# First tile: new places in the Vector and Tensor streams for the layer-0 norm (squares, partition sum, normalisation, features)

A Trainium2 kernel in raw Bass, reviewed for correctness before it was run.

## The reference

~~~python
import numpy as np
import jax
import jax.numpy as jnp
def _softmax(x, axis=-1):
    return jax.nn.softmax(x, axis=axis)
def _gelu(x):
    return jax.nn.gelu(x, approximate=True)
def _silu(x):
    return jax.nn.silu(x)
def _sigmoid(x):
    return jax.nn.sigmoid(x)
def _layernorm(x, axis=-1, eps=1e-05):
    m = jnp.mean(x, axis=axis, keepdims=True)
    v = jnp.var(x, axis=axis, keepdims=True)
    return (x - m) / jnp.sqrt(v + eps)
def _scatter_add(tgt, idx, src, axis=0):
    return tgt.at[idx].add(src)
def _segment_sum(src, seg, n):
    return jax.ops.segment_sum(src, seg, n)
kernel_name = 'mk_dlrm_tower_d1_rec_r8_4e91fe'
def setup_inputs(seed: int=0):
    np.random.seed(seed)
    _w = jnp.asarray
    def _rec_inputs():
        import jax
        import jax.numpy as jnp
        _tk = jax.random.key(seed)
        dense_ctx = jax.random.normal(jax.random.fold_in(_tk, 190), (512, 16), jnp.float32)
        ids = jnp.stack([jax.random.randint(jax.random.fold_in(_tk, 200 + f), (512,), 0, v, jnp.int32) for f, v in enumerate([125000, 1250, 1000, 1000, 1250, 12500, 12500, 1250, 1000, 1250, 1000, 1000, 1000, 12500, 12500, 1000, 1000, 1250, 12500, 125000, 1250, 1250, 12500, 12500, 125000, 1000, 1000, 1250, 12500, 125000, 1250, 1250, 12500, 125000, 125000, 12500, 125000, 125000, 1000])], axis=1)
        tbl_0 = 0.05 * jax.random.normal(jax.random.fold_in(_tk, 500 + 0), (125000, 16), jnp.float32)
        tbl_1 = 0.05 * jax.random.normal(jax.random.fold_in(_tk, 500 + 1), (1250, 16), jnp.float32)
        tbl_2 = 0.05 * jax.random.normal(jax.random.fold_in(_tk, 500 + 2), (1000, 16), jnp.float32)
        tbl_3 = 0.05 * jax.random.normal(jax.random.fold_in(_tk, 500 + 3), (1000, 16), jnp.float32)
        tbl_4 = 0.05 * jax.random.normal(jax.random.fold_in(_tk, 500 + 4), (1250, 16), jnp.float32)
        tbl_5 = 0.05 * jax.random.normal(jax.random.fold_in(_tk, 500 + 5), (12500, 16), jnp.float32)
        tbl_6 = 0.05 * jax.random.normal(jax.random.fold_in(_tk, 500 + 6), (12500, 16), jnp.float32)
        tbl_7 = 0.05 * jax.random.normal(jax.random.fold_in(_tk, 500 + 7), (1250, 16), jnp.float32)
        tbl_8 = 0.05 * jax.random.normal(jax.random.fold_in(_tk, 500 + 8), (1000, 16), jnp.float32)
        tbl_9 = 0.05 * jax.random.normal(jax.random.fold_in(_tk, 500 + 9), (1250, 16), jnp.float32)
        tbl_10 = 0.05 * jax.random.normal(jax.random.fold_in(_tk, 500 + 10), (1000, 16), jnp.float32)
        tbl_11 = 0.05 * jax.random.normal(jax.random.fold_in(_tk, 500 + 11), (1000, 16), jnp.float32)
        tbl_12 = 0.05 * jax.random.normal(jax.random.fold_in(_tk, 500 + 12), (1000, 16), jnp.float32)
        tbl_13 = 0.05 * jax.random.normal(jax.random.fold_in(_tk, 500 + 13), (12500, 16), jnp.float32)
        tbl_14 = 0.05 * jax.random.normal(jax.random.fold_in(_tk, 500 + 14), (12500, 16), jnp.float32)
        tbl_15 = 0.05 * jax.random.normal(jax.random.fold_in(_tk, 500 + 15), (1000, 16), jnp.float32)
        tbl_16 = 0.05 * jax.random.normal(jax.random.fold_in(_tk, 500 + 16), (1000, 16), jnp.float32)
        tbl_17 = 0.05 * jax.random.normal(jax.random.fold_in(_tk, 500 + 17), (1250, 16), jnp.float32)
        tbl_18 = 0.05 * jax.random.normal(jax.random.fold_in(_tk, 500 + 18), (12500, 16), jnp.float32)
        tbl_19 = 0.05 * jax.random.normal(jax.random.fold_in(_tk, 500 + 19), (125000, 16), jnp.float32)
        tbl_20 = 0.05 * jax.random.normal(jax.random.fold_in(_tk, 500 + 20), (1250, 16), jnp.float32)
        tbl_21 = 0.05 * jax.random.normal(jax.random.fold_in(_tk, 500 + 21), (1250, 16), jnp.float32)
        tbl_22 = 0.05 * jax.random.normal(jax.random.fold_in(_tk, 500 + 22), (12500, 16), jnp.float32)
        tbl_23 = 0.05 * jax.random.normal(jax.random.fold_in(_tk, 500 + 23), (12500, 16), jnp.float32)
        tbl_24 = 0.05 * jax.random.normal(jax.random.fold_in(_tk, 500 + 24), (125000, 16), jnp.float32)
        tbl_25 = 0.05 * jax.random.normal(jax.random.fold_in(_tk, 500 + 25), (1000, 16), jnp.float32)
        tbl_26 = 0.05 * jax.random.normal(jax.random.fold_in(_tk, 500 + 26), (1000, 16), jnp.float32)
        tbl_27 = 0.05 * jax.random.normal(jax.random.fold_in(_tk, 500 + 27), (1250, 16), jnp.float32)
        tbl_28 = 0.05 * jax.random.normal(jax.random.fold_in(_tk, 500 + 28), (12500, 16), jnp.float32)
        tbl_29 = 0.05 * jax.random.normal(jax.random.fold_in(_tk, 500 + 29), (125000, 16), jnp.float32)
        tbl_30 = 0.05 * jax.random.normal(jax.random.fold_in(_tk, 500 + 30), (1250, 16), jnp.float32)
        tbl_31 = 0.05 * jax.random.normal(jax.random.fold_in(_tk, 500 + 31), (1250, 16), jnp.float32)
        tbl_32 = 0.05 * jax.random.normal(jax.random.fold_in(_tk, 500 + 32), (12500, 16), jnp.float32)
        tbl_33 = 0.05 * jax.random.normal(jax.random.fold_in(_tk, 500 + 33), (125000, 16), jnp.float32)
        tbl_34 = 0.05 * jax.random.normal(jax.random.fold_in(_tk, 500 + 34), (125000, 16), jnp.float32)
        tbl_35 = 0.05 * jax.random.normal(jax.random.fold_in(_tk, 500 + 35), (12500, 16), jnp.float32)
        tbl_36 = 0.05 * jax.random.normal(jax.random.fold_in(_tk, 500 + 36), (125000, 16), jnp.float32)
        tbl_37 = 0.05 * jax.random.normal(jax.random.fold_in(_tk, 500 + 37), (125000, 16), jnp.float32)
        tbl_38 = 0.05 * jax.random.normal(jax.random.fold_in(_tk, 500 + 38), (1000, 16), jnp.float32)
        _rk = jax.random.fold_in(_tk, 7)
        W_top1 = 0.05 * jax.random.normal(jax.random.fold_in(_tk, 801), (400, 512), jnp.float32)
        W_top2 = 0.0441942 * jax.random.normal(jax.random.fold_in(_tk, 802), (512, 256), jnp.float32)
        W_top3 = 0.0625 * jax.random.normal(jax.random.fold_in(_tk, 803), (256, 1), jnp.float32)
        b_top1 = jnp.zeros((512,), jnp.float32)
        b_top2 = jnp.zeros((256,), jnp.float32)
        return (dense_ctx, ids, tbl_0, tbl_1, tbl_2, tbl_3, tbl_4, tbl_5, tbl_6, tbl_7, tbl_8, tbl_9, tbl_10, tbl_11, tbl_12, tbl_13, tbl_14, tbl_15, tbl_16, tbl_17, tbl_18, tbl_19, tbl_20, tbl_21, tbl_22, tbl_23, tbl_24, tbl_25, tbl_26, tbl_27, tbl_28, tbl_29, tbl_30, tbl_31, tbl_32, tbl_33, tbl_34, tbl_35, tbl_36, tbl_37, tbl_38, W_top1, b_top1, W_top2, b_top2, W_top3)
    dense_ctx, ids, tbl_0, tbl_1, tbl_2, tbl_3, tbl_4, tbl_5, tbl_6, tbl_7, tbl_8, tbl_9, tbl_10, tbl_11, tbl_12, tbl_13, tbl_14, tbl_15, tbl_16, tbl_17, tbl_18, tbl_19, tbl_20, tbl_21, tbl_22, tbl_23, tbl_24, tbl_25, tbl_26, tbl_27, tbl_28, tbl_29, tbl_30, tbl_31, tbl_32, tbl_33, tbl_34, tbl_35, tbl_36, tbl_37, tbl_38, W_top1, b_top1, W_top2, b_top2, W_top3 = _rec_inputs()
    def _L0_rec_setup():
        import jax, jax.numpy as jnp
        import numpy as np
        M_FIELDS = 39
        EMB_D = 16
        UNITS = [128, 128, 128]
        BATCH = 256
        def _cin_forward(x, ws, bs):
            b, m, D = x.shape
            prev = x
            logit = []
            for k in range(len(ws)):
                h = prev.shape[1]
                z = jnp.einsum('bmd,bhd->bdmh', x, prev).reshape(b, D, m * h)
                t = jnp.einsum('bdc,co->bdo', z, ws[k]) + bs[k]
                t = jnp.transpose(t, (0, 2, 1))
                norm = jnp.sqrt(jnp.sum(t * t, axis=(-2, -1), keepdims=True))
                t = t / norm
                logit.append(t)
                prev = t
            return jnp.sum(jnp.concatenate(logit, axis=1), axis=-1)
        key = jax.random.key(seed)
        ks = jax.random.split(key, 4)
        x = jax.random.normal(ks[0], (BATCH, M_FIELDS, EMB_D), dtype=jnp.float32)
        w0 = jax.random.normal(ks[1], (M_FIELDS * M_FIELDS, UNITS[0]), dtype=jnp.float32) * 0.05
        w1 = jax.random.normal(ks[2], (UNITS[0] * M_FIELDS, UNITS[1]), dtype=jnp.float32) * 0.05
        w2 = jax.random.normal(ks[3], (UNITS[1] * M_FIELDS, UNITS[2]), dtype=jnp.float32) * 0.05
        b0 = jnp.zeros((UNITS[0],), dtype=jnp.float32)
        b1 = jnp.zeros((UNITS[1],), dtype=jnp.float32)
        b2 = jnp.zeros((UNITS[2],), dtype=jnp.float32)
        return {'x': x, 'w0': w0, 'w1': w1, 'w2': w2, 'b0': b0, 'b1': b1, 'b2': b2}
    _L0_rec_all = _L0_rec_setup()
    _L0_rec_in = {k: v for k, v in _L0_rec_all.items() if k in ('w0', 'w1', 'w2', 'b0', 'b1', 'b2')}
    del _L0_rec_all
    return {'dense_ctx': dense_ctx, 'ids': ids, 'tbl_0': tbl_0, 'tbl_1': tbl_1, 'tbl_2': tbl_2, 'tbl_3': tbl_3, 'tbl_4': tbl_4, 'tbl_5': tbl_5, 'tbl_6': tbl_6, 'tbl_7': tbl_7, 'tbl_8': tbl_8, 'tbl_9': tbl_9, 'tbl_10': tbl_10, 'tbl_11': tbl_11, 'tbl_12': tbl_12, 'tbl_13': tbl_13, 'tbl_14': tbl_14, 'tbl_15': tbl_15, 'tbl_16': tbl_16, 'tbl_17': tbl_17, 'tbl_18': tbl_18, 'tbl_19': tbl_19, 'tbl_20': tbl_20, 'tbl_21': tbl_21, 'tbl_22': tbl_22, 'tbl_23': tbl_23, 'tbl_24': tbl_24, 'tbl_25': tbl_25, 'tbl_26': tbl_26, 'tbl_27': tbl_27, 'tbl_28': tbl_28, 'tbl_29': tbl_29, 'tbl_30': tbl_30, 'tbl_31': tbl_31, 'tbl_32': tbl_32, 'tbl_33': tbl_33, 'tbl_34': tbl_34, 'tbl_35': tbl_35, 'tbl_36': tbl_36, 'tbl_37': tbl_37, 'tbl_38': tbl_38, 'W_top1': W_top1, 'b_top1': b_top1, 'W_top2': W_top2, 'b_top2': b_top2, 'W_top3': W_top3, 'L0_rec_w0': _L0_rec_in['w0'], 'L0_rec_w1': _L0_rec_in['w1'], 'L0_rec_w2': _L0_rec_in['w2'], 'L0_rec_b0': _L0_rec_in['b0'], 'L0_rec_b1': _L0_rec_in['b1'], 'L0_rec_b2': _L0_rec_in['b2']}
def reference(dense_ctx, ids, tbl_0, tbl_1, tbl_2, tbl_3, tbl_4, tbl_5, tbl_6, tbl_7, tbl_8, tbl_9, tbl_10, tbl_11, tbl_12, tbl_13, tbl_14, tbl_15, tbl_16, tbl_17, tbl_18, tbl_19, tbl_20, tbl_21, tbl_22, tbl_23, tbl_24, tbl_25, tbl_26, tbl_27, tbl_28, tbl_29, tbl_30, tbl_31, tbl_32, tbl_33, tbl_34, tbl_35, tbl_36, tbl_37, tbl_38, W_top1, b_top1, W_top2, b_top2, W_top3, L0_rec_w0, L0_rec_w1, L0_rec_w2, L0_rec_b0, L0_rec_b1, L0_rec_b2):
    import jax
    import jax.numpy as jnp
    def _L0_rec_ref(x, w0, w1, w2, b0, b1, b2):
        import jax, jax.numpy as jnp
        import numpy as np
        M_FIELDS = 39
        EMB_D = 16
        UNITS = [128, 128, 128]
        BATCH = 256
        def _cin_forward(x, ws, bs):
            b, m, D = x.shape
            prev = x
            logit = []
            for k in range(len(ws)):
                h = prev.shape[1]
                z = jnp.einsum('bmd,bhd->bdmh', x, prev).reshape(b, D, m * h)
                t = jnp.einsum('bdc,co->bdo', z, ws[k]) + bs[k]
                t = jnp.transpose(t, (0, 2, 1))
                norm = jnp.sqrt(jnp.sum(t * t, axis=(-2, -1), keepdims=True))
                t = t / norm
                logit.append(t)
                prev = t
            return jnp.sum(jnp.concatenate(logit, axis=1), axis=-1)
        return _cin_forward(x, [w0, w1, w2], [b0, b1, b2])
    e = jnp.stack([tbl_0[ids[:, 0]], tbl_1[ids[:, 1]], tbl_2[ids[:, 2]], tbl_3[ids[:, 3]], tbl_4[ids[:, 4]], tbl_5[ids[:, 5]], tbl_6[ids[:, 6]], tbl_7[ids[:, 7]], tbl_8[ids[:, 8]], tbl_9[ids[:, 9]], tbl_10[ids[:, 10]], tbl_11[ids[:, 11]], tbl_12[ids[:, 12]], tbl_13[ids[:, 13]], tbl_14[ids[:, 14]], tbl_15[ids[:, 15]], tbl_16[ids[:, 16]], tbl_17[ids[:, 17]], tbl_18[ids[:, 18]], tbl_19[ids[:, 19]], tbl_20[ids[:, 20]], tbl_21[ids[:, 21]], tbl_22[ids[:, 22]], tbl_23[ids[:, 23]], tbl_24[ids[:, 24]], tbl_25[ids[:, 25]], tbl_26[ids[:, 26]], tbl_27[ids[:, 27]], tbl_28[ids[:, 28]], tbl_29[ids[:, 29]], tbl_30[ids[:, 30]], tbl_31[ids[:, 31]], tbl_32[ids[:, 32]], tbl_33[ids[:, 33]], tbl_34[ids[:, 34]], tbl_35[ids[:, 35]], tbl_36[ids[:, 36]], tbl_37[ids[:, 37]], tbl_38[ids[:, 38]]], axis=1)
    z = _L0_rec_ref(e, L0_rec_w0, L0_rec_w1, L0_rec_w2, L0_rec_b0, L0_rec_b1, L0_rec_b2)
    z = z.reshape(z.shape[0], -1)
    h = jnp.concatenate([z, dense_ctx], axis=1)
    h = jnp.maximum(h @ W_top1 + b_top1, 0.0)
    h = jnp.maximum(h @ W_top2 + b_top2, 0.0)
    y = h @ W_top3
    return y
_drawn_inputs = setup_inputs
def setup_inputs(seed=0):
    import zlib
    import numpy as np
    out = dict(_drawn_inputs(seed))
    spreads = {'b_top1': (0.0, 0.1),
     'b_top2': (0.0, 0.1),
     'L0_rec_b0': (0.0, 0.1),
     'L0_rec_b1': (0.0, 0.1),
     'L0_rec_b2': (0.0, 0.1)}
    factors = {'tbl_0': 8.0,
     'tbl_1': 8.0,
     'tbl_2': 8.0,
     'tbl_3': 8.0,
     'tbl_4': 8.0,
     'tbl_5': 8.0,
     'tbl_6': 8.0,
     'tbl_7': 8.0,
     'tbl_8': 8.0,
     'tbl_9': 8.0,
     'tbl_10': 8.0,
     'tbl_11': 8.0,
     'tbl_12': 8.0,
     'tbl_13': 8.0,
     'tbl_14': 8.0,
     'tbl_15': 8.0,
     'tbl_16': 8.0,
     'tbl_17': 8.0,
     'tbl_18': 8.0,
     'tbl_19': 8.0,
     'tbl_20': 8.0,
     'tbl_21': 8.0,
     'tbl_22': 8.0,
     'tbl_23': 8.0,
     'tbl_24': 8.0,
     'tbl_25': 8.0,
     'tbl_26': 8.0,
     'tbl_27': 8.0,
     'tbl_28': 8.0,
     'tbl_29': 8.0,
     'tbl_30': 8.0,
     'tbl_31': 8.0,
     'tbl_32': 8.0,
     'tbl_33': 8.0,
     'tbl_34': 8.0,
     'tbl_35': 8.0,
     'tbl_36': 8.0,
     'tbl_37': 8.0,
     'tbl_38': 8.0,
     'L0_rec_w0': 5.899,
     'L0_rec_w1': 8.0,
     'L0_rec_w2': 8.0}
    for name, (base, spread) in spreads.items():
        noise = np.random.default_rng([zlib.crc32(name.encode()), seed]).standard_normal(out[name].shape)
        drawn = base * np.exp(spread * noise) if base else spread * noise
        out[name] = jnp.asarray(drawn.astype(out[name].dtype))
    for name, factor in factors.items():
        out[name] = (out[name] * factor).astype(out[name].dtype)
    return out
~~~

## The kernel before

This version passed the check below.

Parts that the change does not touch are left out, as marked.

~~~python
from contextlib import ExitStack
import concourse.bass as bass
from concourse import mybir
ALU = mybir.AluOpType
ACT = mybir.ActivationFunctionType
F32 = mybir.dt.float32
I32 = mybir.dt.int32
AX_X = mybir.AxisListType.X
P = 128
BATCH = 512
FIELDS = 39
EMB = 16
UNITS = 128
LAYERS = 3
TILE_B = 32
TILES = BATCH // TILE_B
N = TILE_B * EMB
H = N // 2
GROUP = P // TILE_B
GROUPS = -(-FIELDS // GROUP)
LAST_GROUP = FIELDS - GROUP * (GROUPS - 1)
SHIFTS = FIELDS // 2 + 1
PER_STEP = 3
STEPS0 = -(-SHIFTS // PER_STEP)
WIDE = FIELDS * PER_STEP
XT_ROWS = FIELDS + STEPS0 * PER_STEP - 1
LOADS0 = [(0, 2), (2, 4), (4, 6), (6, 7)]
PAIRS = 14
PAIR_GROUPS = -(-PAIRS // GROUP)
PLAIN_IN = [2, 0, 3, 0, 0, 0, 0, 3, 0, 0, 3]
# ... lines 31 to 41 left out
CHUNKS = chunks()
NCH = len(CHUNKS)
XB_ROW = [sum(n for _, _, n in CHUNKS[:c]) for c in range(NCH + 1)]
def chunk_of(row):
    return next(c for c in range(NCH) if XB_ROW[c + 1] > row)
PADS_AT = next(c for c in range(chunk_of(4), NCH) if CHUNKS[c][0] == "P")
FIRST_P = PLAIN_IN.index(0)
LAST_P = NCH - 1 - PLAIN_IN[::-1].index(0)
NP = PAIRS // 2
GATHERS_AFTER = {(1, LAST_P): (0, 7), (2, 6): (7, 8), (2, LAST_P): (8, 10)}
STEPS = 2 * NCH
PAIR_CHUNKS = [(k, c) for k in (1, 2) for c in range(NCH) if CHUNKS[c][0] == "P"]
# ... lines 54 to 56 left out
RING = 14
RING_AT = [1, 3, 7, 10, 1, 5, 10, 0, 4, 8, 5, 1, 3, 7, 10, 0, 5, 9, 0, 3, 7, 11]
def ring_back(s):
    n = CHUNKS[s % NCH][2]
    for d in range(1, STEPS + 1):
        r = (s - d) % STEPS
        if RING_AT[r] < RING_AT[s] + n and RING_AT[s] < RING_AT[r] + CHUNKS[r % NCH][2]:
            return d
RING_BACK = [ring_back(s) for s in range(STEPS)]
SUM_SLOTS = 2
QUADS = [q for q in ((0, PAIRS // GROUP, GROUP), (PAIRS // GROUP, 1, PAIRS % GROUP)) if q[2]]
LEFT, RIGHT = slice(0, UNITS // 2), slice(UNITS // 2, UNITS)
N1, N2 = slice(0, H), slice(H, N)
PIECE = 3
TOP1, TOP2 = 512, 256
DENSE = 16
DENSE_AT = 32
Y_AT = 32
def build(nc, ids_in, base_in, masks_in, table, xt, xq, dense_t, w0a, w0b, w1, w2, b0, b1, b2,
          wt1, bt1, wt2, bt2, wt3, out):
    ctx = ExitStack()
    with ctx:
        def sb(name, shape, dt=F32):
            return ctx.enter_context(nc.sbuf_tensor(name, shape, dt))
        def pb(name):
            return ctx.enter_context(nc.psum_tensor(name, [P, N], F32))
        def sem(name):
            return ctx.enter_context(nc.semaphore(name))
# ... lines 85 to 144 left out
        xr_loaded = [sem(f"xr_loaded{g}") for g in range(len(LOADS0))]
        xb_loaded = [sem(f"xb_loaded{c}") for c in range(NCH)]
        z0_ready = sem("z0_ready")
        z_ready, z_used = sem("z_ready"), sem("z_used")
# ... lines 149 to 165 left out
        def at_first(i):
            return isinstance(i, int) and i == 0
        def chunks_to(i, k, c):
            return STEPS * i + (k - 1) * NCH + c + 1
        def mix_no(i, k):
            return 2 * i + k - 1
# ... lines 172 to 206 left out
        def _(pool):
# ... lines 208 to 240 left out
            def pair_sums(i, k, c):
                p = CHUNKS[c][1]
                at = RING_AT[(k - 1) * NCH + c]
                n = (k - 1) * NP + p
                b11, t3 = z[:, at:at + 2, N1], z[:, at:at + 2, N2]
# ... lines 246 to 256 left out
            def tile(i, mix=True, gathers=True, last=False):
                for k in (1, 2):
                    for c in range(NCH):
                        if CHUNKS[c][0] == "D":
                            continue
                        pair_sums(i, k, c)
                        if k == 1 and c == FIRST_P and mix:
                            mix_rows(i + 1)
                        if gathers and (k, c) in GATHERS_AFTER:
                            gather(i + 2, range(*GATHERS_AFTER[k, c]))
                        if k == 2 and c == PADS_AT and last:
                            nc.gpsimd.memset(xb[:, 3:5, :], 0.0).then_inc(pads_ready, 1)
            gather(0, range(GROUPS))
# ... lines 270 to 278 left out
        def _(sp):
# ... lines 280 to 316 left out
            for g in range(len(LOADS0)):
                sp.wait_ge(xr_loaded[g], 16)
            for c in range(NCH):
                load_chunk(0, c)
                if c == NCH // 2:
                    write_rows(sp, 1)
            sp.wait_ge(xt_written, 96)
# ... lines 324 to 326 left out
            def load_fields(i):
                sp.wait_ge(xq_written, 16 * (i + 1))
                for c in range(NCH):
                    sp.wait_ge(z_ready, chunks_to(i - 1, 2, c))
                    load_chunk(i, c)
# ... lines 332 to 355 left out
        def _(act):
# ... lines 357 to 374 left out
            def copy_x(i):
                act.wait_ge(x3_loaded, 16 * (i + 1))
                if isinstance(i, int) and i == 1:
                    act.wait_ge(feat_ready, 1)
                else:
                    act.wait_ge(z_ready, STEPS * (i - 1))
                nc.scalar.copy(t_ps[1][0:WIDE, :], x3[:, :]).then_inc(x3_copied, 1)
            def copy_b11(i, k):
                for c in range(NCH):
                    if (k, c) in T2_LATER:
                        act.wait_ge(z_ready, chunks_to(i, k, c))
                        if not at_first(i) or t2_count(0, k, c) > 1:
                            act.wait_ge(vector_t2, t2_count(i, k, c) - 1)
                        at = RING_AT[(k - 1) * NCH + c]
                        nc.scalar.copy(b11_ps[k].rearrange("p (r n) -> p r n", r=2), z[:, at:at + 2, N1]
                                       ).then_inc(b11_copied, 1)
            def carry(i, k):
                n = mix_no(i, k)
                act.wait_ge(z_used, chunks_to(i, k, LAST_P))
                if not (at_first(i) and k == 1):
                    act.wait_ge(v_step, 5 * n)
                    act.wait_ge(v_used, n)
                nc.scalar.copy(cross[RIGHT, N2], mix_ps[LEFT, N2]).then_inc(cross_ready, 1)
                nc.scalar.copy(p7_ps[RIGHT, N2], mix_ps[LEFT, N1]).then_inc(cross_ready, 1)
                act.wait_ge(v_step, 5 * n + 2)
                nc.scalar.copy(cross[LEFT, N1], cross[RIGHT, N2]).then_inc(u2_ready, 1)
                nc.scalar.copy(v[LEFT, N1], mix_ps[RIGHT, N1]).then_inc(p1_ready, 1)
            def evacuate1(i, last=False):
                if not last:
                    act.wait_ge(z0_ready, len(LOADS0) * (i + 2))
                if at_first(i):
                    act.wait_ge(scaled1_ready, 1)
                    nc.scalar.activation(t_ps[1][:, :], raw12[:, :], ACT.Identity, bias=bias[:, 1:2]).then_inc(t1_ready, 1)
                    nc.scalar.activation(sq[:, 1, :], raw12[:, :], ACT.Square, bias=bias[:, 1:2]).then_inc(sq_ready[1], 1)
                    nc.scalar.activation(raw12[:, :], raw12[:, :], ACT.Identity, bias=bias[:, 1:2]).then_inc(raw1_ready, 1)
                    return
                act.wait_ge(v_used, mix_no(i, 1) + 1)
                nc.scalar.copy(t_ps[1][:, :], raw12[:, :]).then_inc(t1_ready, 1)
                act.wait_ge(ssum_ready[2], i)
                nc.scalar.activation(sq[:, 1, :], raw12[:, :], ACT.Square).then_inc(sq_ready[1], 1)
            def evacuate2(i):
                act.wait_ge(scaled_ready, i + 1)
                act.wait_ge(ssum_ready[1], i + 1)
                nc.scalar.activation(sq[:, 1, :], raw12[:, :], ACT.Square, bias=bias[:, 2:3]).then_inc(sq_ready[2], 1)
                nc.scalar.activation(raw12[:, :], raw12[:, :], ACT.Identity,
                                     bias=bias[:, 2:3]).then_inc(raw_ready[2], 1)
            def square_root(event, k0, k1):
                act.wait_ge(nrm_ready, event + 1)
                nc.scalar.activation(root[:, k0:k1, :], nrm[:, k0:k1, :], ACT.Sqrt).then_inc(root_ready, 1)
            def tile(i, first=False, last=False):
                if not first:
                    carry(i - 1, 2)
                    evacuate2(i - 1)
                copy_b11(i, 1)
                if not last:
                    copy_x(i + 1)
                carry(i, 1)
                evacuate1(i, last)
                if not last:
                    evacuate0(i + 1)
                copy_b11(i, 2)
                square_root(i + 1, *layers_of(first, last))
            evacuate0(0)
            square_root(0, 0, 1)
            tile(0, first=True)
            with act.Fori(1, TILES - 1) as i:
                tile(i)
            act.dma_start(bt1_sb[:, :], bt1.rearrange("(k p) -> p k", p=P),
                          allow_slow_non_contiguous=True).then_inc(small_loaded, 16)
            act.dma_start(bt2_sb[:, :], bt2.rearrange("(k p) -> p k", p=P),
                          allow_slow_non_contiguous=True).then_inc(small_loaded, 16)
            act.dma_start(wt3_sb[:, :], wt3.rearrange("(k p) a -> p (k a)", p=P),
                          allow_slow_non_contiguous=True).then_inc(small_loaded, 16)
            tile(TILES - 1, last=True)
            carry(TILES - 1, 2)
            evacuate2(TILES - 1)
            square_root(TILES + 1, 2, 3)
            act.wait_ge(small_loaded, 13 * 16)
            for j in range(TOP1 // P):
                act.wait_ge(h1_acc, j + 1)
                nc.scalar.activation(h1[:, j, :], h1_ps[j][:, :], ACT.Relu,
                                     bias=bt1_sb[:, j:j + 1]).then_inc(h1_ready, 1)
            for j in range(TOP2 // P):
                act.wait_ge(h2_acc, j + 1)
                nc.scalar.activation(h2[:, j, :], t_ps[j][:, :], ACT.Relu,
                                     bias=bt2_sb[:, j:j + 1]).then_inc(h2_ready, 1)
            act.wait_ge(y_acc, 1)
            nc.scalar.copy(y_sb, nrm_ps[:, 0:P]).then_inc(y_ready, 1)
        @block.vector
        def _(dve):
            def over_d(x):
                return x.rearrange("p (b a) -> p b a", a=1).broadcast_to([P, TILE_B, EMB])
            def by_sample(x):
                return x.rearrange("p (b d) -> p b d", d=EMB)
            def mixed_weights(k, part):
                for q, groups, count in QUADS:
                    rows = w_sb[k][:, 2 * GROUP * q:2 * GROUP * (q + groups), :].rearrange(
                        "p (q s j) o -> p q s j o", s=2, j=GROUP)
                    a11, a21 = rows[:, :, 0, 0:count, LEFT], rows[:, :, 0, 0:count, RIGHT]
                    a12, a22 = rows[:, :, 1, 0:count, LEFT], rows[:, :, 1, 0:count, RIGHT]
                    mine = slice(GROUP * q, GROUP * q + groups * count)
                    s1, s2, s4 = (s_sb[k][:, r, mine, :].rearrange("p (q j) o -> p q j o", j=count) for r in range(3))
                    if part:
                        dve.wait_ge(s_step[k], part * len(QUADS))
                    else:
                        dve.wait_ge(w_loaded[k], 16)
                    out_, x, y, op = [(s1, a21, a22, ALU.add), (s2, s1, a11, ALU.subtract),
                                      (s4, a12, s2, ALU.subtract), (a21, a11, a21, ALU.subtract)][part]
                    nc.vector.tensor_tensor(out_, x, y, op).then_inc(s_step[k], 1)
            def products0(i, groups):
                if at_first(i):
                    dve.wait_ge(x3_loaded, 16)
                    x = x3[:, :]
                else:
                    dve.wait_ge(x3_copied, i)
                    x = t_ps[1][0:WIDE, :]
                for g in groups:
                    k0, k1 = LOADS0[g]
                    dve.wait_ge(xr_loaded[g], 16 * (i + 1))
                    nc.vector.tensor_tensor(
                        xr[:, k0:k1, :],
                        x.rearrange("p (a n) -> p a n", a=1).broadcast_to([WIDE, k1 - k0, N]),
                        xr[:, k0:k1, :], ALU.mult).then_inc(z0_ready, 1)
            def products(i, k, c):
                s = (k - 1) * NCH + c
                (kind, _, n), at = CHUNKS[c], RING_AT[s]
                if c == 0:
                    dve.wait_ge(t0_ready if k == 1 else t1_ready, i + 1)
                if k == 1:
                    dve.wait_ge(xb_loaded[c], (16 if kind == "D" else 32) * (i + 1))
                back = RING_BACK[s]
                if back <= s:
                    dve.wait_ge(z_used, STEPS * i + s - back + 1)
                elif not at_first(i):
                    dve.wait_ge(z_used, STEPS * (i - 1) + s - back + 1 + STEPS)
                nc.vector.tensor_tensor(
                    z[:, at:at + n, :],
                    t_ps[k - 1][:, :].rearrange("p (a n) -> p a n", a=1).broadcast_to([P, n, N]),
                    xb[:, XB_ROW[c]:XB_ROW[c] + n, :], ALU.mult).then_inc(z_ready, 1)
            def later_t2(i, k, c):
                for kk, cc in VECTOR_T2:
                    if kk == k and cc + T2_LATER[kk, cc] == c:
                        at = RING_AT[(k - 1) * NCH + cc]
                        slot = PAIR_CHUNKS.index((k, cc)) % SUM_SLOTS
                        wait_slot(dve, i, k, cc)
                        dve.wait_ge(b11_copied, t2_count(i, k, cc))
                        nc.vector.tensor_tensor(sums[:, slot, 0, :, :], z[:, at:at + 2, N2],
                                                b11_ps[k].rearrange("p (r n) -> p r n", r=2),
                                                ALU.add).then_inc(vector_t2, 1)
            def shared_sums(i, k):
                n = mix_no(i, k)
                dve.wait_ge(cross_ready, 2 * n + 1)
                nc.vector.tensor_tensor(cross[RIGHT, N2], cross[RIGHT, N2], mix_ps[RIGHT, N1],
                                        ALU.add).then_inc(v_step, 1)
                dve.wait_ge(v_step, 5 * n + 1)
                nc.vector.tensor_tensor(cross[RIGHT, N2], cross[RIGHT, N2], mix_ps[RIGHT, N2],
                                        ALU.add).then_inc(v_step, 1)
                dve.wait_ge(v_step, 5 * n + 2)
                dve.wait_ge(cross_ready, 2 * n + 2)
                nc.vector.tensor_tensor(v[RIGHT, N1], cross[RIGHT, N2], p7_ps[RIGHT, N1], ALU.add).then_inc(v_step, 1)
                dve.wait_ge(v_step, 5 * n + 3)
                nc.vector.tensor_tensor(v[RIGHT, N2], v[RIGHT, N1], p7_ps[RIGHT, N2], ALU.add).then_inc(v_step, 1)
                dve.wait_ge(u2_ready, n + 1)
                nc.vector.tensor_tensor(v[LEFT, N2], cross[LEFT, N1], mix_ps[LEFT, N1], ALU.add).then_inc(v_step, 1)
            def add_shared(i, k):
                n = mix_no(i, k)
                dve.wait_ge(z_used, chunks_to(i, k, NCH - 1))
                dve.wait_ge(v_step, 5 * n + 5)
                dve.wait_ge(p1_ready, n + 1)
                if k == 1 and at_first(i):
                    nc.vector.tensor_tensor(acc[1][:, :], acc[1][:, :], v[:, :], ALU.add).then_inc(v_used, 1)
                    dve.wait_ge(v_used, n + 1)
                    nc.vector.tensor_tensor(by_sample(raw12[:, :]), by_sample(acc[1][:, :]),
                                            over_d(rnorm[:, 0, :]), ALU.mult).then_inc(scaled1_ready, 1)
                elif k == 1:
                    nc.vector.scalar_tensor_tensor(raw12[:, :], acc[1][:, :], bias[:, 1:2], v[:, :],
                                                   ALU.add, ALU.add).then_inc(v_used, 1)
                else:
                    nc.vector.tensor_tensor(acc[2][:, :], acc[2][:, :], v[:, :], ALU.add).then_inc(v_used, 1)
                    dve.wait_ge(v_used, n + 1)
                    nc.vector.tensor_tensor(by_sample(raw12[:, :]), by_sample(acc[2][:, :]),
                                            over_d(rnorm[:, 1, :]), ALU.mult).then_inc(scaled_ready, 1)
            def sum_squares(k, i):
                dve.wait_ge(sq_ready[k], i + 1)
                nc.vector.tensor_reduce(ssum[:, k, :], by_sample(sq[:, min(k, 1), :]),
                                        axis=AX_X, op=ALU.add).then_inc(ssum_ready[k], 1)
            def sum_d(k, i, into=dsum):
                if k != 1:
                    dve.wait_ge(raw_ready[k], i + 1)
                elif at_first(i):
                    dve.wait_ge(raw1_ready, 1)
                nc.vector.tensor_reduce(into[:, k, :], by_sample((traw0 if k == 0 else raw12)[:, :]),
                                        axis=AX_X, op=ALU.add).then_inc(dsum_ready, 1)
            def norm_sums(k, i):
                sum_d(k, i)
                sum_squares(k, i)
            def normalize(event, k0, k1):
                dve.wait_ge(root_ready, event + 1)
                nc.vector.reciprocal(inv[:, k0:k1, :], root[:, k0:k1, :]).then_inc(norm_step, 1)
                dve.wait_ge(norm_step, 4 * event + 1)
                nc.vector.tensor_tensor(prod[:, k0:k1, :], nrm[:, k0:k1, :], inv[:, k0:k1, :],
                                        ALU.mult).then_inc(norm_step, 1)
                dve.wait_ge(norm_step, 4 * event + 2)
                nc.vector.scalar_tensor_tensor(half[:, k0:k1, :], prod[:, k0:k1, :], -0.5, inv[:, k0:k1, :],
                                               ALU.mult, ALU.mult).then_inc(norm_step, 1)
                dve.wait_ge(norm_step, 4 * event + 3)
                nc.vector.scalar_tensor_tensor(rnorm[:, k0:k1, :], half[:, k0:k1, :], 1.5, inv[:, k0:k1, :],
                                               ALU.add, ALU.mult).then_inc(norm_step, 1)
            def features(event, k0, k1, dsum=dsum):
                if k0 == 0:
                    dve.wait_ge(dsum_ready, 1 if at_first(event) else 3 * event)
                else:
                    dve.wait_ge(dsum_ready, LAYERS * TILES - (2 - k0))
                dve.wait_ge(norm_step, 4 * event + 4)
                cols = feat[:, bass.ds(event, 1), :, :].rearrange("p a k b -> p (a k) b")
                nc.vector.tensor_tensor(cols[:, k0:k1, :], dsum[:, k0:k1, :], rnorm[:, k0:k1, :],
                                        ALU.mult).then_inc(feat_ready, 1)
            def scale0(i):
                nc.vector.scalar_tensor_tensor(by_sample(t_ps[0][:, :]), by_sample(acc0[:, :]), bias[:, 0:1],
                                               over_d(rnorm[:, 0, :]), ALU.add, ALU.mult).then_inc(t0_ready, 1)
            def tile(i, first=False, last=False):
                for c in range(NCH):
                    products(i, 1, c)
                    later_t2(i, 1, c)
                    if c == 1 and first:
                        sum_squares(0, 0)
                        sum_d(0, 0, dsum_alone)
                    if c == 2 and first:
                        normalize(0, 0, 1)
                        features(0, 0, 1, dsum_alone)
                    if c == 1 and not first:
                        shared_sums(i - 1, 2)
                    if c == 3 and not first:
                        add_shared(i - 1, 2)
                    if c == 7 and not first:
                        norm_sums(2, i - 1)
                    if c == 9 and not last:
                        products0(i + 1, (0, 1, 2,))
                    if c == 10 and not last:
                        products0(i + 1, (3,))
                shared_sums(i, 1)
                add_shared(i, 1)
                for c in range(NCH):
                    products(i, 2, c)
                    later_t2(i, 2, c)
                    if c == 3:
                        norm_sums(1, i)
                    if c == 5 and not last:
                        norm_sums(0, i + 1)
                    if c == 8:
                        normalize(i + 1, *layers_of(first, last))
                    if c == 9:
                        features(i + 1, *layers_of(first, last))
                        if not last:
                            scale0(i + 1)
            dve.wait_ge(w0a_loaded, 16)
            dve.wait_ge(w0b_loaded, 16)
            nc.vector.tensor_tensor(w0_sb[:, :, :], w0_sb[:, :, :], w0m, ALU.add).then_inc(w0_ready, 1)
            for part in range(4):
                mixed_weights(1, part)
            for part in range(2):
                mixed_weights(2, part)
            products0(0, range(len(LOADS0)))
            for part in range(2, 4):
                mixed_weights(2, part)
            tile(0, first=True)
            with dve.Fori(1, TILES - 1) as i:
                tile(i)
            tile(TILES - 1, last=True)
            shared_sums(TILES - 1, 2)
            add_shared(TILES - 1, 2)
            sum_squares(2, TILES - 1)
            sum_d(2, TILES - 1, dsum_alone)
            normalize(TILES + 1, 2, 3)
            features(TILES + 1, 2, 3, dsum_alone)
        @block.tensor
        def _(pe):
            def layer0(i):
                if not at_first(i):
                    pe.wait_ge(raw_ready[0], i)
                    pe.wait_ge(t0_ready, i)
                for g, (k0, k1) in enumerate(LOADS0):
                    pe.wait_ge(z0_ready, len(LOADS0) * i + g + 1)
                    for k in range(k0, k1):
                        for o in (LEFT, RIGHT):
                            last = nc.tensor.matmul(acc0[o, :], w0_sb[:, k, o], xr[:, k, :],
                                                    start=(k == 0), stop=(k == STEPS0 - 1))
                last.then_inc(acc0_ready, 1)
            def direct(i, k, c):
                _, field, n = CHUNKS[c]
                at = RING_AT[(k - 1) * NCH + c]
                for r in range(n):
                    for o in (LEFT, RIGHT):
                        last = nc.tensor.matmul(acc[k][o, :], w_sb[k][:, field + r, o], z[:, at + r, :],
                                                start=(c == 0 and r == 0), stop=(c == NCH - 1 and r == n - 1),
                                                skip_group_check=True)
                last.then_inc(z_used, 1)
            def pairs(i, k, c):
                p = CHUNKS[c][1]
                at = RING_AT[(k - 1) * NCH + c]
                n = (k - 1) * NP + p
                slot = n % SUM_SLOTS
                first, final = c == FIRST_P, c == LAST_P
                def block(bank, side, cols, weights, moving, start=False, stop=False):
                    return nc.tensor.matmul(bank[side, cols], weights, moving, start=start, stop=stop,
                                            skip_group_check=True)
                for r, (a, b) in enumerate(pair_fields(p)):
                    s4 = s_sb[k][:, 2, 2 * p + r, :]
                    block(acc[k], LEFT, N1, w_sb[k][:, b, LEFT], z[:, at + 2 + r, N1])
                    block(mix_ps, RIGHT, N1, w_sb[k][:, a, LEFT], z[:, at + r, N1], first and r == 0, final and r == 1)
                    block(acc[k], LEFT, N2, s4, z[:, at + 2 + r, N2])
                    block(p7_ps, RIGHT, N1, w_sb[k][:, a, RIGHT], z[:, at + r, N2], first and r == 0, final and r == 1)
                pe.wait_ge(vector_t2 if (k, c) in T2_LATER else pool_t2, t2_count(i, k, c))
                block(mix_ps, LEFT, N2, s_sb[k][:, 1, 2 * p, :], sums[:, slot, 0, 0, :], first, final)
                block(mix_ps, RIGHT, N2, s_sb[k][:, 1, 2 * p + 1, :], sums[:, slot, 0, 1, :], False, final)
                pe.wait_ge(t41_ready, t41_count(i, k, c))
                for r, (a, b) in enumerate(pair_fields(p)):
                    block(mix_ps, LEFT, N1, s_sb[k][:, 0, 2 * p + r, :], sums[:, slot, 2, r, :], False, final and r == 1)
                    last = block(acc[k], RIGHT, N1, w_sb[k][:, b, RIGHT], sums[:, slot, 1, r, :])
                last.then_inc(z_used, 1)
            def layer(i, k, chunks, first=False):
                for c in chunks:
                    if c == 0 and not at_first(i):
                        if k == 1:
                            pe.wait_ge(v_used, mix_no(i - 1, 1) + 1)
                        else:
                            pe.wait_ge(scaled_ready, i)
                    if first and c == 0:
                        pe.wait_ge(s_step[k], 4 * len(QUADS))
                    if c == FIRST_P and not (at_first(i) and k == 1):
                        pe.wait_ge(v_step, 5 * mix_no(i, k))
                        pe.wait_ge(p1_ready, mix_no(i, k))
                    pe.wait_ge(z_ready, chunks_to(i, k, c))
                    if CHUNKS[c][0] == "D":
                        direct(i, k, c)
                    else:
                        pairs(i, k, c)
            def add_partitions(event, k0, k1):
                for k in range(k0, k1):
                    pe.wait_ge(ssum_ready[k], event - k + 1)
                if not at_first(event):
                    pe.wait_ge(feat_ready, event)
                for o in (LEFT, RIGHT):
                    last = nc.tensor.matmul(nrm_ps[o, k0 * TILE_B:k1 * TILE_B], ones[:, :],
                                            ssum[:, k0:k1, :].rearrange("p k b -> p (k b)"),
                                            start=True, stop=True)
                last.then_inc(nrm_ready, 1)
            def tile(i, first=False, last=False):
                if first:
                    layer(i, 1, range(2), first)
                    add_partitions(0, 0, 1)
                    layer(i, 1, range(2, NCH))
                else:
                    layer(i, 1, range(NCH))
                if not last:
                    layer0(i + 1)
                layer(i, 2, range(0, 6), first)
                add_partitions(i + 1, *layers_of(first, last))
                layer(i, 2, range(6, NCH), first)
            pe.wait_ge(w0_ready, 1)
            pe.wait_ge(ones_ready, 1)
            layer0(0)
            tile(0, first=True)
            with pe.Fori(1, TILES - 1) as i:
                tile(i)
            tile(TILES - 1, last=True)
            pe.wait_ge(small_loaded, 13 * 16)
            pe.wait_ge(feat_ready, TILES + 1)
            pe.wait_ge(raw_ready[0], TILES)
            pe.wait_ge(v_used, mix_no(TILES - 1, 1) + 1)
            for j in range(TOP1 // P):
                o = slice(j * P, (j + 1) * P)
                if j == 2:
                    pe.wait_ge(v_step, 5 * mix_no(TILES, 1))
                    pe.wait_ge(p1_ready, mix_no(TILES, 1))
                    add_partitions(TILES + 1, 2, 3)
                for k in range(LAYERS - 1):
                    nc.tensor.matmul(h1_ps[j][:, :], wt1_sb[:, k, o], feat[:, k:k + TILES, k, :],
                                     start=(k == 0), stop=False)
            for j in range(TOP1 // P):
                r = slice(j * DENSE_AT, (j + 1) * DENSE_AT)
                nc.tensor.matmul(h1_ps[j][:, :], wt1d_sb[r, :], dense_sb[r, :], start=False, stop=False)
            pe.wait_ge(feat_ready, TILES + 2)
            for j in range(TOP1 // P):
                o = slice(j * P, (j + 1) * P)
                nc.tensor.matmul(h1_ps[j][:, :], wt1_sb[:, LAYERS - 1, o], feat[:, LAYERS - 1:LAYERS - 1 + TILES, LAYERS - 1, :],
                                 start=False, stop=True).then_inc(h1_acc, 1)
            for k in range(TOP1 // P):
                pe.wait_ge(h1_ready, k + 1)
                for j in range(TOP2 // P):
                    last = nc.tensor.matmul(t_ps[j][:, :], wt2_sb[:, k, j * P:(j + 1) * P], h1[:, k, :],
                                            start=(k == 0), stop=(k == TOP1 // P - 1))
                    if k == TOP1 // P - 1:
                        last.then_inc(h2_acc, 1)
            for k in range(TOP2 // P):
                pe.wait_ge(h2_ready, k + 1)
                for g in range(BATCH // P):
                    last = nc.tensor.matmul(nrm_ps[g * Y_AT:g * Y_AT + 1, 0:P], wt3_sb[:, k:k + 1],
                                            h2[:, k, g * P:(g + 1) * P],
                                            start=(k == 0), stop=(k == TOP2 // P - 1))
            last.then_inc(y_acc, 1)
def kernel(**inputs):
    import numpy as np
    import concourse.bacc as bacc
    from concourse import mybir as mb
    from concourse.bass_utils import run_bass_kernel_spmd as run
    a = {name: np.ascontiguousarray(v) for name, v in inputs.items()}
    tables = [a[f"tbl_{f}"] for f in range(FIELDS)]
    vocab = [t.shape[0] for t in tables]
    starts = np.concatenate([[0], np.cumsum(vocab)])[:FIELDS]
    ids = np.zeros((BATCH, GROUPS * GROUP), np.int32)
    ids[:, :FIELDS] = a["ids"]
    ids = ids.reshape(TILES, TILE_B, GROUPS, GROUP).transpose(3, 1, 0, 2).reshape(P, TILES * GROUPS)
    base = np.zeros(GROUPS * GROUP, np.int32)
    base[:FIELDS] = starts
    base = np.repeat(base.reshape(GROUPS, GROUP).T, TILE_B, axis=0)
    w0 = a["L0_rec_w0"].reshape(FIELDS, FIELDS, UNITS)
    w0a, w0b = (np.zeros((WIDE, STEPS0, UNITS), np.float32) for _ in range(2))
    h = np.arange(FIELDS)
    for k in range(STEPS0):
        for j in range(PER_STEP):
            s = k + STEPS0 * j
            if s < SHIFTS:
                w0a[j::PER_STEP, k] = w0[h, (h + s) % FIELDS]
            if 0 < s < SHIFTS:
                w0b[j::PER_STEP, k] = w0[(h + s) % FIELDS, h]
    def by_unit(w):
        w = w.reshape(FIELDS // PIECE, PIECE, UNITS, UNITS).transpose(0, 2, 1, 3)
        return np.ascontiguousarray(w.reshape(FIELDS // PIECE, UNITS, PIECE * UNITS))
    second = (np.arange(P) % TILE_B >= TILE_B // 2).astype(np.float32)
    masks = np.stack([1.0 - 2.0 * second, second], axis=1).astype(np.float32)
    ins = {
        "ids": np.ascontiguousarray(ids), "base": np.ascontiguousarray(base), "masks": np.ascontiguousarray(masks), "table": np.concatenate(tables),
        "dense_t": np.ascontiguousarray(a["dense_ctx"].T), "w0a": w0a, "w0b": w0b,
        "w1": by_unit(a["L0_rec_w1"]), "w2": by_unit(a["L0_rec_w2"]), "b0": a["L0_rec_b0"], "b1": a["L0_rec_b1"],
        "b2": a["L0_rec_b2"], "wt1": a["W_top1"], "bt1": a["b_top1"], "wt2": a["W_top2"], "bt2": a["b_top2"],
        "wt3": a["W_top3"],
    }
    nc = bacc.Bacc("TRN2", target_bir_lowering=False, num_devices=1, dynamic_dma_scratch_size=4096)
    t = {n: nc.dram_tensor(f"in_{n}", v.shape, mb.dt.from_np(v.dtype), kind="ExternalInput").ap()
         for n, v in ins.items()}
    xt = nc.dram_tensor("xt", [TILES, XT_ROWS, N], mb.dt.float32, kind="Internal").ap()
    xq = nc.dram_tensor("xq", [TILES, GROUP * PAIR_GROUPS, N], mb.dt.float32, kind="Internal").ap()
    out = nc.dram_tensor("out_y", [BATCH, 1], mb.dt.float32, kind="ExternalOutput").ap()
    build(nc, t["ids"], t["base"], t["masks"], t["table"], xt, xq, t["dense_t"], t["w0a"], t["w0b"], t["w1"], t["w2"],
          t["b0"], t["b1"], t["b2"], t["wt1"], t["bt1"], t["wt2"], t["bt2"], t["wt3"], out)
    r = run(nc, [{f"in_{n}": v for n, v in ins.items()}], core_ids=[0])
    return r.results[0]["out_y"]
~~~

## The change

In the first tile the layer-1 products do not need the layer-0 norm, because they use the unscaled t0; `add_shared(0, 1)` multiplies by `rnorm[:, 0, :]` later. The change therefore moves `sum_squares(0, 0)` and `sum_d` from chunk 1 to chunk 6, and `normalize`/`features` from chunk 2 to chunk 8. On the Tensor engine `add_partitions(0, 0, 1)` moves from after chunk 1 to after chunk 7. The aim is to let products and matmuls of the first tile start flowing before Vector has to wait for the round trip through Tensor and Scalar.

~~~diff
--- before.py
+++ after.py
@@ -595,12 +595,12 @@
             def tile(i, first=False, last=False):
                 for c in range(NCH):
                     products(i, 1, c)
                     later_t2(i, 1, c)
-                    if c == 1 and first:
+                    if c == 6 and first:
                         sum_squares(0, 0)
                         sum_d(0, 0, dsum_alone)
-                    if c == 2 and first:
+                    if c == 8 and first:
                         normalize(0, 0, 1)
                         features(0, 0, 1, dsum_alone)
                     if c == 1 and not first:
                         shared_sums(i - 1, 2)
@@ -720,11 +720,11 @@
                                             start=True, stop=True)
                 last.then_inc(nrm_ready, 1)
             def tile(i, first=False, last=False):
                 if first:
-                    layer(i, 1, range(2), first)
+                    layer(i, 1, range(8), first)
                     add_partitions(0, 0, 1)
-                    layer(i, 1, range(2, NCH))
+                    layer(i, 1, range(8, NCH))
                 else:
                     layer(i, 1, range(NCH))
                 if not last:
                     layer0(i + 1)
~~~

## The check

The check is the build for the chip, then a run in the instruction-level simulator with its race detector on. The run must end, and the outputs must be finite and agree with the reference within bounds. The ways it can end:

A. it passes
B. a data race: two accesses to the same memory (SBUF, PSUM or DRAM) that nothing orders, a PSUM bank conflict among them
C. a semaphore race: a wait that different increments can meet, or an increment or clear that is not ordered with a wait and can change what the wait sees
D. deadlock or hang: instructions wait on each other for ever, whether the build finds the cycle, the simulator stops, or the run times out
E. NaN or inf turns up in an output or on the way
F. wrong values: finite, but they differ from the reference by more than the check allows
G. a read of memory that was never written or still holds another tile's data, or an access out of bounds
H. the build refuses the kernel: no space, an operand or instruction that the hardware rules do not allow, or a check of the builder such as low-precision accumulation
I. the chip stops the program with an error

## The review, before the run

**Order across the four engines, first tile (greatest risk).** The norm makes a round trip:
- Vector `sum_squares(0, 0)` raises `ssum_ready[0]`.
- Tensor `add_partitions(0, 0, 1)` raises `nrm_ready`.
- Scalar `square_root(0, 0, 1)` raises `root_ready`.
- Vector `normalize` follows.

The Vector and Tensor legs moved. The Scalar leg did not: its stream is still `evacuate0(0)`, `square_root(0, 0, 1)`, `tile(0, first=True)`. The Trainium skill's PSUM page says the ScalarE queue is strict FIFO, and a wait blocks what follows it. Nothing in Scalar's `tile(0)` can run until `nrm_ready` reaches 1.

The first thing in that tile is `copy_b11(0, 1)`. For each `(1, c)` in `T2_LATER` it copies b11 into PSUM and raises `b11_copied`. Vector's `later_t2` waits for that before raising `vector_t2`, and Tensor's `pairs` waits on `vector_t2 if (k, c) in T2_LATER else pool_t2`.

`PLAIN_IN = [2, 0, 3, 0, 0, 0, 0, 3, 0, 0, 3]` makes the pair chunks 1, 3, 4, 5, 6, 8, 9.

Before the change, Tensor did only chunks 0 and 1 ahead of `add_partitions`. Since that version passed, `(1, 1)` cannot be in `T2_LATER`. Now Tensor must finish 0 to 7, including 3, 4, 5 and 6. If any of those four is in `T2_LATER`, the cycle closes:
- Tensor in that chunk waits for `vector_t2`.
- Vector waits for `b11_copied`.
- Scalar waits for `nrm_ready`.
- Tensor would raise `nrm_ready` only after chunk 7.

**Is one of the four in `T2_LATER`?** The definition is in the omitted lines 54 to 56.
- `copy_b11(i, 1)` and `b11_ps[1]` exist, so layer 1 very likely has at least one entry.
- Ring reuse distance is 3 for chunks 3 to 6, which allows a delay of one or two chunks.
- Chunk 8 (rows 4–7) is overwritten by chunk 10 (rows 5–7) at distance 2, so it could be delayed only by one.
- Chunk 9 would hold up `copy_x(i + 1)`, which follows all the layer-1 copies and which `products0` needs at c == 9.
- In later tiles Scalar is idle from about chunk 4, after `evacuate2(i - 1)`, until `carry(i, 1)`. Chunks 4 to 6 are the natural choice.

Only a layer-1 set confined to chunks 8 and 9 escapes.

**Ring, without that cycle.** Products of chunk 6 need `z_used` ≥ 4, chunk 7 ≥ 5, chunk 8 ≥ 6. Tensor can reach 6 from products alone, so the ring itself adds no deadlock.

**Checked and found safe.**
- `dsum_ready` ≥ 1 and `norm_step` ≥ 4 for `features(0)` are met by increments earlier in Vector's own stream. Counts do not change.
- `copy_x(1)` waits for `feat_ready` ≥ 1, now raised at c == 8. `products0(1)` needs the copy only at c == 9, so that order holds.
- Apart from `features(0)`, which follows `normalize` at c == 8, `rnorm[:, 0, :]` is first read in `add_shared(0, 1)`, after chunk 10, so chunk 8 is early enough.
- `ssum`, `sq[:, 0]` and `traw0` are rewritten only for tile 1, after `layer0(1)`, which follows all of `layer(0, 1)`.
- `add_partitions` with `start=True` on `nrm_ps` already ran with the `acc[1]`, `mix_ps` and `p7_ps` groups open. Moving it later opens no new bank conflict in the code shown.
- `layer(i, 1, range(8, NCH))` without `first` loses nothing, since `s_step` is waited for at c == 0.
- The later tiles and the final tile are untouched; shapes, dtypes and arithmetic are the same.

**Least trust:** Scalar's unchanged `square_root(0, 0, 1)` ahead of `copy_b11(0, 1)`, against Tensor's `layer(i, 1, range(8), first)`. Moving `add_partitions` past a chunk that needs a b11 copy requires moving the square root in Scalar's stream too.

Chances: A 20%, B 3%, C 1%, D 73%, E 0.5%, F 1%, G 0.5%, H 0.5%, I 0.5%.

Forecast: D.

## The result

The version deadlocked.

~~~text
DeadlockException: Deadlock detected!
simulate(): machine quiescent with 44 timeline(s) still parked — deadlock:
  core 0 I-1129: parked on SemWait { wait: SyncWait { sync_type: semaphore, id: 141, ant_name: Some("b11_copied"), wait_mode: sem_ge_imm, wait_value: Some(1), wait_reg: None }, receive_overhead_ns: 7 }
  core 0 I-1131: parked on DeviceAcquire { device: Engine { engine: DVE, component: WAIT_STAGE }, role: OTHER, parts: DeviceParts { mask: 65535, mode: 0 } }
  core 0 I-150: parked on SemWait { wait: SyncWait { sync_type: semaphore, id: 142, ant_name: Some("vector_t2"), wait_mode: sem_ge_imm, wait_value: Some(1), wait_reg: None }, receive_overhead_ns: 35 }
  core 0 I-152: parked on DeviceAcquire { device: Engine { engine: Pool, component: WAIT_STAGE }, role: OTHER, parts: DeviceParts { mask: 65535, mode: 0 } }
  core 0 I-1727: parked on DeviceAcquire { device: Engine { engine: PE, component: WAIT_STAGE }, role: OTHER, parts: DeviceParts { mask: 65535, mode: 0 } }
  core 0 I-1727: parked on SemWait { wait: SyncWait { sync_type: semaphore, id: 142, ant_name: Some("vector_t2"), wait_mode: sem_ge_imm, wait_value: Some(1), wait_reg: None }, receive_overhead_ns: 29 }
  core 0 I-1728: parked on DeviceAcquire { device: Engine { engine: PE, component: WAIT_STAGE }, role: OTHER, parts: DeviceParts { mask: 65535, mode: 0 } }
  core 0 I-1730: parked on DeviceAcquire { device: Engine { engine: PE, component: WAIT_STAGE }, role: OTHER, parts: DeviceParts { mask: 65535, mode: 0 } }
  core 0 I-1731: parked on DeviceAcquire { device: Engine { engine: PE, component: WAIT_STAGE }, role: OTHER, parts: DeviceParts { mask: 65535, mode: 0 } }
  core 0 I-1732: parked on DeviceAcquire { device: Engine { engine: PE, component: WAIT_STAGE }, role: OTHER, parts: DeviceParts { mask: 65535, mode: 0 } }
  core 0 I-1733: parked on DeviceAcquire { device: Engine { engine: PE, component: WAIT_STAGE }, role: OTHER, parts: DeviceParts { mask: 65535, mode: 0 } }
  core 0 I-1735: parked on DeviceAcquire { device: Engine { engine: PE, component: WAIT_STAGE }, role: OTHER, parts: DeviceParts { mask: 65535, mode: 0 } }
  core 0 I-1736: parked on DeviceAcquire { device: Engine { engine: PE, component: WAIT_STAGE }, role: OTHER, parts: DeviceParts { mask: 65535, mode: 0 } }
  core 0 I-1737: parked on DeviceAcquire { device: Engine { engine: PE, component: ISSUE_QUEUE }, role: OTHER, parts: DeviceParts { mask: 65535, mode: 0 } }
[cut]
~~~

## The repair

A later version passed the same check. Against the failing version:

~~~diff
--- before.py
+++ after.py
@@ -377,18 +377,20 @@
                 if isinstance(i, int) and i == 1:
                     act.wait_ge(feat_ready, 1)
                 else:
                     act.wait_ge(z_ready, STEPS * (i - 1))
                 nc.scalar.copy(t_ps[1][0:WIDE, :], x3[:, :]).then_inc(x3_copied, 1)
             def copy_b11(i, k):
                 for c in range(NCH):
                     if (k, c) in T2_LATER:
                         act.wait_ge(z_ready, chunks_to(i, k, c))
+                        if at_first(i) and t2_count(0, k, c) == 1:
+                            act.wait_ge(raw_ready[0], 1)
                         if not at_first(i) or t2_count(0, k, c) > 1:
                             act.wait_ge(vector_t2, t2_count(i, k, c) - 1)
                         at = RING_AT[(k - 1) * NCH + c]
                         nc.scalar.copy(b11_ps[k].rearrange("p (r n) -> p r n", r=2), z[:, at:at + 2, N1]
                                        ).then_inc(b11_copied, 1)
             def carry(i, k):
                 n = mix_no(i, k)
                 act.wait_ge(z_used, chunks_to(i, k, LAST_P))
                 if not (at_first(i) and k == 1):
@@ -420,28 +422,29 @@
                                      bias=bias[:, 2:3]).then_inc(raw_ready[2], 1)
             def square_root(event, k0, k1):
                 act.wait_ge(nrm_ready, event + 1)
                 nc.scalar.activation(root[:, k0:k1, :], nrm[:, k0:k1, :], ACT.Sqrt).then_inc(root_ready, 1)
             def tile(i, first=False, last=False):
                 if not first:
                     carry(i - 1, 2)
                     evacuate2(i - 1)
                 copy_b11(i, 1)
+                if first:
+                    square_root(0, 0, 1)
                 if not last:
                     copy_x(i + 1)
                 carry(i, 1)
                 evacuate1(i, last)
                 if not last:
                     evacuate0(i + 1)
                 copy_b11(i, 2)
                 square_root(i + 1, *layers_of(first, last))
             evacuate0(0)
-            square_root(0, 0, 1)
             tile(0, first=True)
             with act.Fori(1, TILES - 1) as i:
                 tile(i)
             act.dma_start(bt1_sb[:, :], bt1.rearrange("(k p) -> p k", p=P),
                           allow_slow_non_contiguous=True).then_inc(small_loaded, 16)
             act.dma_start(bt2_sb[:, :], bt2.rearrange("(k p) -> p k", p=P),
                           allow_slow_non_contiguous=True).then_inc(small_loaded, 16)
             act.dma_start(wt3_sb[:, :], wt3.rearrange("(k p) a -> p (k a)", p=P),
                           allow_slow_non_contiguous=True).then_inc(small_loaded, 16)
~~~

## Which parts matter

Each of these was run through the same check:

- only the part of the repair at lines 386 to 386 (from `if not at_first(i) or t2_count(0, k, c) > 1:`) of the failing version: deadlocked, as before
- only the part of the repair at lines 429 to 429 (from `if not last:`) of the failing version: deadlocked, as before
- only the part of the repair at lines 438 to 438 (from `square_root(0, 0, 1)`) of the failing version: failed with a data race ("RaceCondition: Single-core race (core 0) / WRITE(acc0) without proper synchronization with prior op READ(acc0) which is Activation instruction #11, but this WRITE is only synchronized with Activation instructions through #9. / Prior Instruction I-887 : ACT Activation out=[dt.float32@traw0_set:[[512, 128], [1, 512]]] in=[dt.float32@acc0_set:[[512, 128], [1, 512]], dt.float32@bias_set:[[3, 128], [1, 1]], 1, 0] func=ActivationFunctionType.Identity  update:S[raw_ready0]++1")
- the repair without its part at lines 386 to 386 (from `if not at_first(i) or t2_count(0, k, c) > 1:`) of the failing version: failed with a data race ("RaceCondition: Single-core race (core 0) / WRITE(acc0) without proper synchronization with prior op READ(acc0) which is Activation instruction #11, but this WRITE is only synchronized with Activation instructions through #9. / Prior Instruction I-887 : ACT Activation out=[dt.float32@traw0_set:[[512, 128], [1, 512]]] in=[dt.float32@acc0_set:[[512, 128], [1, 512]], dt.float32@bias_set:[[3, 128], [1, 1]], 1, 0] func=ActivationFunctionType.Identity  update:S[raw_ready0]++1")
- the repair without its part at lines 429 to 429 (from `if not last:`) of the failing version: deadlocked, as before
- the repair without its part at lines 438 to 438 (from `square_root(0, 0, 1)`) of the failing version: deadlocked, as before

## Why

**The cycle.** Scalar's stream for the start is `evacuate0(0)`, `square_root(0, 0, 1)`, `tile(0, first=True)`. The square root first does `act.wait_ge(nrm_ready, event + 1)`, here 1. `copy_b11(i, 1)`, which raises `b11_copied`, is inside the tile and so comes later.

Tensor alone raises `nrm_ready`, in `add_partitions(0, 0, 1)`. The change placed this call after `layer(i, 1, range(8), first)`, so Tensor first has to finish chunks 0 to 7. In a pair chunk listed in `T2_LATER`, `pairs` waits for `vector_t2`. Vector raises that in `later_t2`, but only after `dve.wait_ge(b11_copied, t2_count(i, k, cc))`.

So Tensor, ahead of `add_partitions`, waits for Vector's `vector_t2`. Vector, ahead of that increment, waits for Scalar's `b11_copied`. Scalar, ahead of that copy, waits for Tensor's `nrm_ready`.

**The message.** I-1129 waits for `b11_copied` to reach 1, with I-1131 queued behind the DVE wait stage. I-1727 waits for `vector_t2` to reach 1 on PE. I-150 waits for the same count beside a parked Pool instruction, which fits a Pool consumer held up from outside the cycle. Scalar's own line is not in the printed part; its place follows from the code.

Pair chunks are 1, 3, 4, 5, 6, 8 and 9. The old version ran chunk 1 ahead of `add_partitions` and passed, so chunk 1 is not a `T2_LATER` chunk. The first one is therefore among 3, 4, 5 and 6. Which of these it is, the lines shown do not settle.

**The repair.** Two parts cure the deadlock together: the deletion of `square_root(0, 0, 1)` after `evacuate0(0)`, and its return after `copy_b11(i, 1)`. Scalar then copies b11 before it waits for the norm.

- Without the deletion, the old early wait remains and the run deadlocks.
- Without the return, the run also deadlocks. The likely reason is that nobody raises `root_ready` for `normalize(0, 0, 1)`; that run's message is not printed.
- The added call alone deadlocks, since the early wait still stands.
- The deletion alone ends in the data race on `acc0` described below.

The third part, `act.wait_ge(raw_ready[0], 1)`, has no share in curing the deadlock: it only adds a wait and raises no semaphore, and alone it deadlocks as before. It closes a hazard on `acc0`. Without it the checker reports a write to `acc0` not ordered after the read by I-887, the `Identity` that updates `raw_ready0`.

The new wait stands before the first b11 copy, so `b11_ps[1]` most likely overlays `acc0`, with Scalar's copy as the writer. Tensor's next writer, `layer0(1)`, already waits for `raw_ready[0]`. In the version before the change, Vector supplied this order: `sum_d(0, 0, dsum_alone)` waited for `raw_ready[0]` at c == 1, ahead of the `z_ready` increments of chunk 2 and later, and the copy of a chunk from 3 to 6 waits for one of those. The change moved `sum_d` behind the product of chunk 6, so those increments no longer imply it. In the version before the change, `nrm_ready` followed `sq_ready[0]`, not `raw_ready[0]`; whether the early `nrm_ready` wait also covered I-887 there depends on `evacuate0`. The definitions of `b11_ps` and `evacuate0` are left out, so the overlay is an inference.

The move cures the deadlock rather than silencing the check. It also relies on no layer-1 `T2_LATER` chunk being 9: that copy would need Vector past `normalize` at c == 8, which itself waits for the square root. The pass supports this.

**Not part of the cycle.** Moving Vector's calls to c == 6 and c == 8 does not create this cycle, but leaving Tensor's call after chunk 1 would not have worked with them. Tensor would stop at `z_used` = 2 awaiting `ssum_ready[0]`, while Vector's product for chunk 5 needs `z_used` ≥ 3 (not run).

## On a chip

Yes, the kernel would hang: the Trainium skill's architecture page says that each engine has its own stream and synchronises only through semaphores, and its hang-debugging page names an unsatisfiable set of semaphore waits as a cause of hangs. No chip run is shown, and whether the `acc0` hazard would corrupt data there is not settled.

## The review in hindsight

The forecast was right, and the cause matches the message. The deciding step was to write out the norm's round trip across engines and notice that "The Vector and Tensor legs moved. The Scalar leg did not". It then followed `vector_t2` back to `b11_copied` and to a copy that stands after Scalar's wait for `nrm_ready`. The earlier version's pass was used to exclude chunk 1 from `T2_LATER`, and the remaining doubt, the left-out table, was kept to a stated probability.

One real gap is in the remedy. The review says that the change "requires moving the square root in Scalar's stream too" and stops there. The run of the repair without its `raw_ready[0]` wait shows that this move alone ends in a race on `acc0`. The review did not notice that the moved `sum_d` had also ordered I-887 ahead of the b11 copy, through its wait for `raw_ready[0]` and the later `z_ready` increments; the lines that would show the overlay are left out.

## What to carry to other kernels

When one leg of a round trip between engines moves later, list every engine's leg and look at what each in-order stream holds behind its wait. If the work now placed ahead of the moved leg needs something queued behind another engine's wait for that leg, the program deadlocks. Before moving a step that waits, ask which buffer reuses that wait also orders through later increments of the same stream: here `sum_d` went behind the products whose `z_ready` had carried its `raw_ready[0]` wait, moving the square root alone then traded the deadlock for a race, and an explicit wait was needed.
